# Reordering the per-tile steps of the last MoE expert loop on the Activation, Pool and Tensor engines

A Trainium2 kernel in raw Bass, reviewed for correctness before it was run.

## The reference

~~~python
import numpy as np
import jax
import jax.numpy as jnp
def _softmax(x, axis=-1):
    return jax.nn.softmax(x, axis=axis)
def _gelu(x):
    return jax.nn.gelu(x, approximate=True)
def _silu(x):
    return jax.nn.silu(x)
def _sigmoid(x):
    return jax.nn.sigmoid(x)
def _layernorm(x, axis=-1, eps=1e-05):
    m = jnp.mean(x, axis=axis, keepdims=True)
    v = jnp.var(x, axis=axis, keepdims=True)
    return (x - m) / jnp.sqrt(v + eps)
def _scatter_add(tgt, idx, src, axis=0):
    return tgt.at[idx].add(src)
def _segment_sum(src, seg, n):
    return jax.ops.segment_sum(src, seg, n)
kernel_name = 'mk_gnn_ffn_d2_gnn_r16_70a71f'
def setup_inputs(seed: int=0):
    np.random.seed(seed)
    _w = jnp.asarray
    def _rec_inputs():
        import jax
        import jax.numpy as jnp
        _gk = jax.random.key(seed)
        x = -0.0003713 + 1 * jax.random.normal(jax.random.fold_in(_gk, 1), (6250, 256), jnp.float32)
        src = jax.random.randint(jax.random.fold_in(_gk, 2), (100000,), 0, 6250, jnp.int32)
        dst = jnp.minimum((6250 * jax.random.uniform(jax.random.fold_in(_gk, 3), (100000,)) ** 2.0).astype(jnp.int32), 99999)
        _o = jnp.argsort(dst, stable=True)
        src = src[_o]
        dst = dst[_o]
        edge_attr_64 = 0.000189758 + 1.00013 * jax.random.normal(jax.random.fold_in(_gk, 12), (100000, 64), jnp.float32)
        return (x, src, dst, edge_attr_64)
    x, src, dst, edge_attr_64 = _rec_inputs()
    def _L0_gnn_setup():
        import jax, jax.numpy as jnp
        import numpy as np
        N_NODES = 3125
        N_EDGES = 50000
        NODE_IN = 256
        EDGE_OUT = 64
        GLOBAL_IN = 128
        NODE_OUT = 256
        HIDDEN = 512
        N_GRAPHS = 64
        key = jax.random.key(seed)
        ks = jax.random.split(key, 8)
        x = jax.random.normal(ks[0], (N_NODES, NODE_IN), dtype=jnp.float32)
        edge_index = jax.random.randint(ks[1], (2, N_EDGES), 0, N_NODES, dtype=jnp.int64)
        edge_attr = jax.random.normal(ks[2], (N_EDGES, EDGE_OUT), dtype=jnp.float32)
        u = jax.random.normal(ks[3], (N_GRAPHS, GLOBAL_IN), dtype=jnp.float32)
        batch = jnp.sort(jax.random.randint(ks[4], (N_NODES,), 0, N_GRAPHS, dtype=jnp.int64))
        in_dim = NODE_IN + EDGE_OUT + GLOBAL_IN
        b1s = 1.0 / np.sqrt(in_dim)
        b2s = 1.0 / np.sqrt(HIDDEN)
        W1 = jax.random.uniform(ks[5], (in_dim, HIDDEN), dtype=jnp.float32, minval=-b1s, maxval=b1s)
        b1 = jnp.zeros((HIDDEN,), dtype=jnp.float32)
        W2 = jax.random.uniform(ks[6], (HIDDEN, NODE_OUT), dtype=jnp.float32, minval=-b2s, maxval=b2s)
        b2 = jnp.zeros((NODE_OUT,), dtype=jnp.float32)
        return {'x': x, 'edge_index': edge_index, 'edge_attr': edge_attr, 'u': u, 'batch': batch, 'W1': W1, 'b1': b1, 'W2': W2, 'b2': b2}
    _L0_gnn_all = _L0_gnn_setup()
    _L0_gnn_in = {k: v for k, v in _L0_gnn_all.items() if k in ('u', 'W1', 'b1', 'W2', 'b2')}
    del _L0_gnn_all
    def _L0_ffn_setup():
        import math
        import jax, jax.numpy as jnp
        import numpy as np
        CAPACITY_FACTOR = 1.25
        TOP_K = 2
        LN_EPS = 1e-05
        def _layer_norm(x, gamma, beta):
            mu = jnp.mean(x, axis=-1, keepdims=True)
            var = jnp.var(x, axis=-1, keepdims=True)
            return (x - mu) * jax.lax.rsqrt(var + LN_EPS) * gamma + beta
        key = jax.random.key(seed)
        ks = jax.random.split(key, 4)
        B, S, D, F, E = (8, 256, 256, 512, 8)
        x = jax.random.normal(ks[0], (B, S, D), dtype=jnp.float32)
        Wr = jax.random.normal(ks[1], (D, E), dtype=jnp.float32) / np.sqrt(D)
        br = jnp.zeros((E,), jnp.float32)
        W1 = jax.random.normal(ks[2], (E, D, F), dtype=jnp.float32) / np.sqrt(D)
        b1 = jnp.zeros((E, F), jnp.float32)
        W2 = jax.random.normal(ks[3], (E, F, D), dtype=jnp.float32) / np.sqrt(F)
        b2 = jnp.zeros((E, D), jnp.float32)
        gamma = jnp.ones((D,), jnp.float32)
        beta = jnp.zeros((D,), jnp.float32)
        return {'x': x, 'Wr': Wr, 'br': br, 'W1': W1, 'b1': b1, 'W2': W2, 'b2': b2, 'gamma': gamma, 'beta': beta}
    _L0_ffn_all = _L0_ffn_setup()
    _L0_ffn_in = {k: v for k, v in _L0_ffn_all.items() if k in ('Wr', 'br', 'W1', 'b1', 'W2', 'b2', 'gamma', 'beta')}
    del _L0_ffn_all
    def _L1_gnn_setup():
        import jax, jax.numpy as jnp
        import numpy as np
        N_NODES = 3125
        key = jax.random.key(seed)
        k1, k2, k3 = jax.random.split(key, 3)
        x = jax.random.normal(k1, (N_NODES, 256), dtype=jnp.float32)
        W = jax.random.normal(k2, (256, 256), dtype=jnp.float32) * (1.0 / np.sqrt(256))
        edge_index = jax.random.randint(k3, (2, 100000), 0, N_NODES, dtype=jnp.int64)
        return {'x': x, 'W': W, 'edge_index': edge_index}
    _L1_gnn_all = _L1_gnn_setup()
    _L1_gnn_in = {k: v for k, v in _L1_gnn_all.items() if k in ('W',)}
    del _L1_gnn_all
    def _L1_ffn_setup():
        import math
        import jax, jax.numpy as jnp
        import numpy as np
        CAPACITY_FACTOR = 1.25
        key = jax.random.key(seed)
        ks = jax.random.split(key, 5)
        B, L, D, F, E = (8, 512, 256, 1024, 8)
        h = jax.random.normal(ks[0], (B, L, D), dtype=jnp.float32)
        gate_w = jax.random.normal(ks[1], (D, E), dtype=jnp.float32) * 0.02
        gate_b = jnp.zeros((E,), dtype=jnp.float32)
        w1 = jax.random.normal(ks[2], (E, D, F), dtype=jnp.float32) * (1.0 / math.sqrt(D))
        b1 = jnp.zeros((E, F), dtype=jnp.float32)
        w2 = jax.random.normal(ks[3], (E, F, D), dtype=jnp.float32) * (1.0 / math.sqrt(F))
        b2 = jnp.zeros((E, D), dtype=jnp.float32)
        return {'h': h, 'gate_w': gate_w, 'gate_b': gate_b, 'w1': w1, 'b1': b1, 'w2': w2, 'b2': b2}
    _L1_ffn_all = _L1_ffn_setup()
    _L1_ffn_in = {k: v for k, v in _L1_ffn_all.items() if k in ('gate_w', 'gate_b', 'w1', 'b1', 'w2', 'b2')}
    del _L1_ffn_all
    return {'x': x, 'src': src, 'dst': dst, 'edge_attr_64': edge_attr_64, 'L0_gnn_u': _L0_gnn_in['u'], 'L0_gnn_W1': _L0_gnn_in['W1'], 'L0_gnn_b1': _L0_gnn_in['b1'], 'L0_gnn_W2': _L0_gnn_in['W2'], 'L0_gnn_b2': _L0_gnn_in['b2'], 'L0_ffn_Wr': _L0_ffn_in['Wr'], 'L0_ffn_br': _L0_ffn_in['br'], 'L0_ffn_W1': _L0_ffn_in['W1'], 'L0_ffn_b1': _L0_ffn_in['b1'], 'L0_ffn_W2': _L0_ffn_in['W2'], 'L0_ffn_b2': _L0_ffn_in['b2'], 'L0_ffn_gamma': _L0_ffn_in['gamma'], 'L0_ffn_beta': _L0_ffn_in['beta'], 'L1_gnn_W': _L1_gnn_in['W'], 'L1_ffn_gate_w': _L1_ffn_in['gate_w'], 'L1_ffn_gate_b': _L1_ffn_in['gate_b'], 'L1_ffn_w1': _L1_ffn_in['w1'], 'L1_ffn_b1': _L1_ffn_in['b1'], 'L1_ffn_w2': _L1_ffn_in['w2'], 'L1_ffn_b2': _L1_ffn_in['b2']}
def reference(x, src, dst, edge_attr_64, L0_gnn_u, L0_gnn_W1, L0_gnn_b1, L0_gnn_W2, L0_gnn_b2, L0_ffn_Wr, L0_ffn_br, L0_ffn_W1, L0_ffn_b1, L0_ffn_W2, L0_ffn_b2, L0_ffn_gamma, L0_ffn_beta, L1_gnn_W, L1_ffn_gate_w, L1_ffn_gate_b, L1_ffn_w1, L1_ffn_b1, L1_ffn_w2, L1_ffn_b2):
    import jax
    import jax.numpy as jnp
    def _L0_gnn_ref(x, edge_index, edge_attr, u, batch, W1, b1, W2, b2):
        import jax, jax.numpy as jnp
        import numpy as np
        N_NODES = 3125
        N_EDGES = 50000
        NODE_IN = 256
        EDGE_OUT = 64
        GLOBAL_IN = 128
        NODE_OUT = 256
        HIDDEN = 512
        N_GRAPHS = 64
        n = x.shape[0]
        src = edge_index[0]
        sums = jax.ops.segment_sum(edge_attr, src, num_segments=n)
        counts = jax.ops.segment_sum(jnp.ones((edge_attr.shape[0],), edge_attr.dtype), src, num_segments=n)
        edge_attr_agg = sums / jnp.maximum(counts, 1.0)[:, None]
        u_expanded = u[batch]
        combined = jnp.concatenate([x, edge_attr_agg, u_expanded], axis=1)
        h = jax.nn.relu(combined @ W1 + b1)
        return h @ W2 + b2
    def _L0_ffn_ref(x, Wr, br, W1, b1, W2, b2, gamma, beta):
        import math
        import jax, jax.numpy as jnp
        import numpy as np
        CAPACITY_FACTOR = 1.25
        TOP_K = 2
        LN_EPS = 1e-05
        def _layer_norm(x, gamma, beta):
            mu = jnp.mean(x, axis=-1, keepdims=True)
            var = jnp.var(x, axis=-1, keepdims=True)
            return (x - mu) * jax.lax.rsqrt(var + LN_EPS) * gamma + beta
        B, S, D = x.shape
        E = Wr.shape[1]
        N = B * S
        K = TOP_K
        logits = jnp.mean(x, axis=1) @ Wr + br
        routing_weights = jax.nn.softmax(logits, axis=-1)
        capacity = float(math.ceil(N * CAPACITY_FACTOR / E))
        expected_loads = routing_weights.sum(axis=0) * (N / B)
        scale = jnp.where(expected_loads > capacity, capacity / expected_loads, 1.0)
        routing_weights = jax.nn.softmax(routing_weights * scale, axis=-1)
        rw_tok = jnp.broadcast_to(routing_weights[:, None, :], (B, S, E)).reshape(N, E)
        top_w, top_i = jax.lax.top_k(rw_tok, K)
        top_w = jax.nn.softmax(top_w, axis=-1)
        xf = x.reshape(N, D)
        h = jax.nn.gelu(jnp.einsum('nd,edf->enf', xf, W1) + b1[:, None, :], approximate=False)
        y = jnp.einsum('enf,efd->end', h, W2) + b2[:, None, :]
        w_dense = jnp.zeros((N, E), x.dtype).at[jnp.arange(N)[:, None], top_i].add(top_w)
        out = jnp.einsum('ne,end->nd', w_dense, y).reshape(B, S, D)
        out = _layer_norm(out + x, gamma, beta)
        return out
    def _L1_gnn_ref(x, W, edge_index):
        import jax, jax.numpy as jnp
        import numpy as np
        N_NODES = 3125
        N = x.shape[0]
        src, dst = (edge_index[0], edge_index[1])
        h = x @ W
        deg = jax.ops.segment_sum(jnp.ones_like(dst, dtype=h.dtype), dst, num_segments=N)
        deg_inv_sqrt = jnp.where(deg > 0, jax.lax.rsqrt(jnp.maximum(deg, 1)), 0.0)
        norm = deg_inv_sqrt[src] * deg_inv_sqrt[dst]
        msgs = h[src] * norm[:, None]
        out = jax.ops.segment_sum(msgs, dst, num_segments=N)
        return out
    def _L1_ffn_ref(h, gate_w, gate_b, w1, b1, w2, b2):
        import math
        import jax, jax.numpy as jnp
        import numpy as np
        CAPACITY_FACTOR = 1.25
        B, L, D = h.shape
        E = gate_w.shape[1]
        T = B * L
        C = max(1, math.ceil(CAPACITY_FACTOR * T / E))
        x = h.reshape(T, D)
        logits = x @ gate_w + gate_b
        probs = jax.nn.softmax(logits, axis=-1)
        idx = jnp.argmax(probs, axis=-1)
        prb = jnp.take_along_axis(probs, idx[:, None], axis=1)[:, 0]
        one_hot = jax.nn.one_hot(idx, E, dtype=jnp.float32)
        pos = (jnp.cumsum(one_hot, axis=0) * one_hot).sum(-1).astype(jnp.int32) - 1
        kept = pos < C
        pos_safe = jnp.where(kept, pos, C)
        buf = jnp.zeros((E, C, D), dtype=h.dtype).at[idx, pos_safe].set(x, mode='drop')
        hmid = jax.nn.relu(jnp.einsum('ecd,edf->ecf', buf, w1) + b1[:, None, :])
        ybuf = jnp.einsum('ecf,efd->ecd', hmid, w2) + b2[:, None, :]
        pos_g = jnp.minimum(pos, C - 1)
        y_tok = ybuf[idx, pos_g] * (prb * kept)[:, None]
        y = y_tok.reshape(B, L, D)
        y = jnp.nan_to_num(y, nan=0.0, posinf=10000.0, neginf=-10000.0)
        return y
    edge_index = jnp.stack([src, dst])
    batch0 = jnp.zeros((6250,), jnp.int32)
    x = x + _L0_gnn_ref(_layernorm(x, axis=-1), edge_index, edge_attr_64, L0_gnn_u, batch0, L0_gnn_W1, L0_gnn_b1, L0_gnn_W2, L0_gnn_b2)
    x = x + _L0_ffn_ref(_layernorm(x, axis=-1)[None], L0_ffn_Wr, L0_ffn_br, L0_ffn_W1, L0_ffn_b1, L0_ffn_W2, L0_ffn_b2, L0_ffn_gamma, L0_ffn_beta)[0]
    x = x + _L1_gnn_ref(_layernorm(x, axis=-1), L1_gnn_W, edge_index)
    x = x + _L1_ffn_ref(_layernorm(x, axis=-1)[None], L1_ffn_gate_w, L1_ffn_gate_b, L1_ffn_w1, L1_ffn_b1, L1_ffn_w2, L1_ffn_b2)[0]
    return x
_drawn_inputs = setup_inputs
def setup_inputs(seed=0):
    import zlib
    import numpy as np
    out = dict(_drawn_inputs(seed))
    spreads = {'L0_gnn_b1': (0.0, 0.1),
     'L0_gnn_b2': (0.0, 0.1),
     'L0_ffn_br': (0.0, 0.8),
     'L0_ffn_b1': (0.0, 0.306),
     'L0_ffn_b2': (0.0, 0.1),
     'L0_ffn_gamma': (1.0, 0.2),
     'L0_ffn_beta': (0.0, 0.1),
     'L1_ffn_gate_b': (0.0, 0.1),
     'L1_ffn_b1': (0.0, 0.8),
     'L1_ffn_b2': (0.0, 0.8)}
    factors = {}
    for name, (base, spread) in spreads.items():
        noise = np.random.default_rng([zlib.crc32(name.encode()), seed]).standard_normal(out[name].shape)
        drawn = base * np.exp(spread * noise) if base else spread * noise
        out[name] = jnp.asarray(drawn.astype(out[name].dtype))
    for name, factor in factors.items():
        out[name] = (out[name] * factor).astype(out[name].dtype)
    return out
~~~

## The kernel before

This version passed the check below.

Parts that the change does not touch are left out, as marked.

~~~python
import concourse.bass as bass
from concourse import mybir
from contextlib import ExitStack
NODES, EDGES, D, DE, DG = 6250, 100000, 256, 64, 128
P = 125
T, ET = NODES // P, EDGES // P
GT = 2
G, N = T // GT, GT * P
EB = 10
B = ET // EB
K = 5
HID0, HID1, HID2 = 512, 512, 1024
E, CAP = 8, 977
SLOTS = 1000
ST = SLOTS // P
HB = B // 2
CB = (4, 12, 8, 8, 8, 20, 12, 8)
CFIRST = tuple(sum(CB[:c]) for c in range(len(CB)))
CLAST = tuple(CFIRST[c] + CB[c] - 1 for c in range(len(CB)))
GA = 14
BR = 128
TB = -(-NODES // BR)
CG = tuple(-(-((EB * P * n + TB * (BR - 1)) // BR) // GA) for n in CB)
GFIRST = tuple(sum(CG[:c]) for c in range(len(CB)))
NGA = sum(CG)
CW = DE + 1
RW = CW + 2
PB = 7
ND = 5
DB = CFIRST[ND]
CAPS = (2, 3, 2, 2, 2)
RANGES = ((288, (0, 1), 0), (352, (2,), 0), (464, (3,), 0), (304, (4,), 0), (304, (4,), 304))
SPAN = (288, 288, 352, 464, 608)
FIRST_OF = (0, 0, 2, 3, 4)
KT = GA * sum(CG)
KD = GA * sum(CG[:ND]) + max(CAPS)
FARM = 131072.0
WN = 96
HB0 = 2 * DB
NHB = 2 * B - HB0
NB = NODES + 128
MADD = tuple((r, c) for r in range(len(RANGES)) for c in RANGES[r][1])
WP = GA // 2
NV = 4
NS = 4
FAR = 65536.0
ROOT_AT = 20
XH_AT = 30
A2_AT = 42
WEIGHTS_AT = 28
ZHALF = 7
CT = ET // G
ZSEM = (0, 1, 2, 2, 3, 3, 4, 4)
HW = EB // 2
MEAN, RSTD, PROB = range(D, D + 3)
XW = D + 3
EPS = 1e-5
FMAX = 3.4028234663852886e38
# ... lines 59 to 89 left out
def build(nc, a, out):
    f32, f32r, bf16, i32, u32 = mybir.dt.float32, mybir.dt.float32r, mybir.dt.bfloat16, mybir.dt.int32, mybir.dt.uint32
    ALU, ACT, AX = mybir.AluOpType, mybir.ActivationFunctionType, mybir.AxisListType.X
    ctx = ExitStack()
    with ctx:
        def sb(name, shape, dt=f32):
            return ctx.enter_context(nc.sbuf_tensor(name, shape, dt))
        def sem(name):
            return ctx.enter_context(nc.semaphore(name))
# ... lines 99 to 102 left out
        def dram(name, rows, cols):
            return nc.dram_tensor(name, (rows, cols), f32, kind="Internal").ap()
        sorted_rows = [dram(f"sorted{c}", CG[c] * GA * BR, RW) for c in range(len(CB))]
        node_sum = [dram(f"node_sum{k}", NODES + P, D) for k in range(K)]
        hid_x = nc.dram_tensor("hid_x", (G, 128, 4 * N), f32, kind="Internal").ap()
# ... lines 108 to 111 left out
        sorted_ends = nc.dram_tensor("sorted_ends", (BR, 2, KD), f32, kind="Internal").ap()
# ... lines 113 to 127 left out
        KEPT = 3 * ET
# ... lines 129 to 185 left out
        ps = ctx.enter_context(nc.psum_tensor("ps", [128, 8, 512], f32))
# ... lines 187 to 192 left out
        SL = SL.rearrange("p (t q) -> p t q", t=EB)
        rowb = rowb.bitcast(i32).rearrange("p (s t q) -> p s t q", s=2, t=EB)
        S = S.rearrange("p (s t q) -> p s t q", s=2, t=EB)
# ... lines 196 to 309 left out
        XE = -(-2 * ST * XW // 8) * 8
# ... lines 311 to 388 left out
        QN = E * ST // GT
        QE = ST // GT
        HALF = (2, 3, 6, 7)
        HALF0 = (2, 3, 6, 1)
        def chunk_of(b):
            return max(c for c in range(len(CB)) if CFIRST[c] <= b)
        def of_expert(e, es, j):
            return (e, es, j) if j < QE else (e + 1, 1 - es, j - QE)
        def weight_piece(k, w1_, w2_):
            return w1_[:, k, :] if k < 2 else w2_[:, 4 * (k - 2):4 * (k - 1), :]
        block = ctx.enter_context(nc.Block())
        @block.sync
        def _(sp):
# ... lines 402 to 523 left out
            def load_expert(e, s=None):
# ... lines 525 to 528 left out
                else:
                    sp.wait_ge(s_y5, (e - 1) * QE)
                sp.dma_start(w1E[:, s], a["L1_ffn_w1"][bass.ds(e, 1)].rearrange("a (c p) f -> p (a c) f", p=128)).then_inc(s_wE[s], 16)
                sp.dma_start(w2E[:, s], a["L1_ffn_w2"][bass.ds(e, 1)].rearrange("a (c p) d -> p (a c) d", p=128)).then_inc(s_wE[s], 16)
# ... lines 533 to 540 left out
        def _(act):
# ... lines 542 to 730 left out
                act.wait_ge(s_adj, ADJ + q + 12 * i + 1)
                if not (isinstance(i, int) and q + 12 * i < 2):
                    act.wait_ge(s_prod, PROD + q + 12 * i - 1)
                act.activation(adj[:, s, 0:w], ps[:, 2 + s, 0:w], ACT.Copy).then_inc(s_adje, 1)
            def copy_turn(r, i):
                for m in range(4):
                    for k in range(3 * m, 3 * m + 3):
                        adjacency_copy(r, r * TB + k + 1, i)
                    hb = r * 16 + i * 4 + m + 2
                    if not (isinstance(hb, int) and hb + 1 >= NHB):
                        sources(hb + 1, (m + 3) % 4, r * 4 + i + (m + 3) // 4)
                    if not (isinstance(hb, int) and hb >= NHB):
                        select_nodes(hb, (m + 2) % 4)
            def in_order_copies():
                for hb in range(3):
                    sources(hb, hb, 0)
                select_nodes(0, 0)
                select_nodes(1, 1)
                for r in range(len(RANGES)):
                    adjacency_copy(r, r * TB, 0)
                    turns(act, r, copy_turn)
            def msg_copy(b, s=None):
                s = b % 2 if s is None else s
                act.wait_ge(s_mmm, b + 1)
                if not (isinstance(b, int) and b < 2):
                    for k in range(K):
                        act.wait_ge(s_mt[k], 16 * EB // K * (b - 1))
                act.activation(ms[:, s].rearrange("p (h t) d -> p h (t d)", h=5), ps[0:P, 0:5, :], ACT.Copy).then_inc(s_mcp, 1)
            act.wait_ge(s_sched, 1)
            act.wait_ge(s_back, 64)
            with act.If_eq(act.to_reg(act.value_load(in_order[0:1, 0:1], min_val=0, max_val=1)), 1):
                in_order_copies()
            with act.Else():
                act.wait_ge(s_branch, 1)
                z2 = hT[0:P, 0, :, :].rearrange("p m n -> p (m n)")
                for k in range(K):
                    for c in range(8):
                        act.dma_start(node_sum[k].rearrange("(p t) d -> p (t d)", p=P)[:, c * 1632:(c + 1) * 1632], z2[:, 0:1632]).then_inc(s_fzd, 16)
                in_turns(act, steps, msg_copy, B, 2, 2, 2)
                act.wait_ge(s_fzd, 16 * 8 * K)
            def gate_copy(g, s=None):
                s = g % 2 if s is None else s
                act.wait_ge(s_t3, g + 1)
                act.activation(xTg[:, s], ps[:, s, 0:2 * N].rearrange("p (c n) -> p c n", c=2), ACT.Copy).then_inc(s_t3e, 1)
            in_turns(act, steps, gate_copy, G, 4, 3, 2)
            act.wait_ge(s_gate, 1)
            act.activation(gate[:, 1, :], gate[:, 1, :], ACT.Exp).then_inc(s_e1x, 1)
            def split_weights(e, es, k):
                act.activation(weight_piece(k, w1_hi[es], w2_hi[es]), weight_piece(k, w1E[:, es], w2E[:, es]), ACT.Copy).then_inc(s_whi, 1)
            def T5_hi(q, s):
                act.wait_ge(s_t5, q + 1)
                act.activation(xT_hi[:, s], ps[:, s, 0:2 * N].rearrange("p (c n) -> p c n", c=2), ACT.Copy).then_inc(s_t5hi, 1)
            def hidden5(q, s, es):
                fixed = isinstance(q, int)
                def hi(i):
                    act.wait_ge(s_h5e, q * 4 + (i + 1))
                    act.activation(h_hi[:, s, 2 * i:2 * i + 2, :], h_whole[:, 2 * i:2 * i + 2, :], ACT.Copy).then_inc(s_hhi, 1)
                if not (fixed and q < 2):
                    act.wait_ge(s_o5, q - 1)
                for i in range(4):
                    if not (fixed and q == 0):
                        act.wait_ge(s_hlo, q * 4 + (i - 3))
                    act.wait_ge(s_h5, q * 4 + (i + 1))
                    for m in (2 * i, 2 * i + 1):
                        i_ = act.activation(h_whole[:, m, :], ps[:, HALF[i], m % 2 * N:(m % 2 + 1) * N], ACT.Relu, bias=b1E[:, es, m:m + 1])
                    i_.then_inc(s_h5e, 1)
                    if i:
                        hi(i - 1)
                hi(3)
            def expert(e, es=None):
                last = isinstance(e, int) and e == E - 1
                es = e % 2 if es is None else es
                for j in range(QE):
                    q, s = e * QE + j, j % 2
                    if not (last and j >= QE - 2):
                        T5_hi(q + 2, s)
                    if not (last and j == QE - 1):
                        hidden5(q + 1, 1 - s, of_expert(e, es, j + 1)[1])
                    if j >= 2 and not last:
                        act.wait_ge(s_wE[1 - es], uses(e + 1, 1 - es, 64))
                        for k in range(2 * j - 4, 2 * j - 2):
                            split_weights(e + 1, 1 - es, k)
            act.wait_ge(s_base, 16 * G)
            for i in range(2):
                act.wait_ge(s_rows[i], 16 * ((G + 1 - i) // 2))
            act.wait_ge(s_wE[0], 64)
            for k in range(4):
                split_weights(0, 0, k)
            T5_hi(0, 0)
            T5_hi(1, 1)
            hidden5(0, 0, 0)
            in_turns(act, steps, expert, E, 2, 2, 2)
        @block.gpsimd
        def _(pool):
            steps = Steps()
            nc.gpsimd.memset(ident[:, :], 0.0).then_inc(s_pool, steps.up())
            nc.gpsimd.memset(not_first[:, :], 0.0).then_inc(s_pool, steps.up())
            nc.gpsimd.memset(before[:, :], 0.0).then_inc(s_pool, steps.up())
            nc.gpsimd.memset(ones[:, :], 1.0).then_inc(s_pool, steps.up())
            nc.gpsimd.memset(neg_half[:, :], -0.5).then_inc(s_pool, steps.up())
            for k in range(NV):
                nc.gpsimd.memset(va[k][:, :, DE:CW], 1.0).then_inc(s_pool, steps.up())
            nc.gpsimd.iota(iota_i[:, :], [[1, 2 * P]], base=0, channel_multiplier=0).then_inc(s_pool, steps.up())
            pool.wait_ge(s_pool, steps.value())
            nc.gpsimd.affine_select(out=ident[:, :], in_=ident[:, :], compare_op=ALU.not_equal, fill=1.0, base=0,
                                    pattern=[[-1, 128]], channel_multiplier=1).then_inc(s_pool, steps.up())
            nc.gpsimd.affine_select(out=before[:, :], in_=before[:, :], compare_op=ALU.is_ge, fill=1.0, base=0,
                                    pattern=[[-1, P]], channel_multiplier=1).then_inc(s_pool, steps.up())
            nc.gpsimd.affine_select(out=not_first[:, :], in_=not_first[:, :], compare_op=ALU.is_ge, fill=1.0, base=0,
                                    pattern=[[1, P]], channel_multiplier=-1).then_inc(s_pool, steps.up())
            nc.gpsimd.tensor_copy(iota_f[:, :], iota_i[:, :]).then_inc(s_pool, steps.up())
            nc.gpsimd.tensor_copy(hi_iota[:, :], iota_i[0:P, 0:T]).then_inc(s_pool, steps.up())
            nc.gpsimd.tensor_copy(e_iota[:, :], iota_i[0:P, 0:E]).then_inc(s_pool, steps.up())
            pool.wait_ge(s_pool, steps.value())
            nc.gpsimd.iota(iota_i[:, 0:T], [[P, T]], base=0, channel_multiplier=1).then_inc(s_pool, steps.up())
            pool.wait_ge(s_pool, steps.value())
            nc.gpsimd.tensor_copy(n_iota[:, :], iota_i[0:P, 0:T]).then_inc(s_pool, steps.up())
            nc.gpsimd.tensor_scalar(spare[:, :], iota_i[0:P, 0:1], float(NODES), None, ALU.add).then_inc(s_const, 1)
            def put_rows(b, k, c):
                pool.wait_ge(s_va[k], b * 4 + (16 - 4 * k))
                pool.wait_ge(s_col, b + 1)
                pool.nop(nofuse=True)
                for i in range(EB):
                    nc.gpsimd.indirect_dma_start(sorted_rows[c], bass.IndirectOffsetOnAxis(to_row[k][:, i:i + 1], 0), va[k][:, i, :], None).then_inc(s_put[k], 16)
            def put_blocks(c, first, last):
                with pool.Fori(first // NV, last // NV) as i:
                    for k in range(NV):
                        put_rows(i * NV + k, k, c)
            def root(ready, done, n, out_, in_):
                pool.wait_ge(ready, n)
                nc.gpsimd.tensor_tensor(out_, in_, neg_half[:, 0:in_.shape[1]], ALU.pow).then_inc(done, 1)
            for c in range(len(CB)):
                pool.wait_ge(s_zreg[ZSEM[c]], 16 * sum(CG[k] for k in range(len(CB)) if ZSEM[k] == ZSEM[c]))
                if CB[c] == NV:
                    for k in range(NV):
                        put_rows(CFIRST[c] + k, k, c)
                elif CFIRST[c] < ROOT_AT <= CLAST[c]:
                    put_blocks(c, CFIRST[c], ROOT_AT)
                    root(s_v0, s_r0, 1, rstd1[:, :], rstd1[:, :])
                    put_blocks(c, ROOT_AT, CLAST[c] + 1)
                else:
                    put_blocks(c, CFIRST[c], CLAST[c] + 1)
            pool.wait_ge(s_deg, 1)
            nc.gpsimd.tensor_tensor(dis[:, :], deg[:, :], neg_half[:, :], ALU.pow).then_inc(s_pool, steps.up())
            pool.wait_ge(s_pool, steps.value())
            nc.gpsimd.tensor_tensor(dis[:, :], dis[:, :], has[:, :], ALU.mult).then_inc(s_dis, 1)
            def mlp_roots(g, s=None):
                s = g % 2 if s is None else s
                root(s_v1, s_r1, g + 1, rstd1[:, bass.ds(g * GT, GT)], var2[:, s, :])
            in_turns(pool, steps, mlp_roots, G, 0, 3, 2)
            def hidden0_lo(g, s, quarters):
                for i in quarters:
# ... lines 883 to 893 left out
                if not (fixed and g == G - 1):
                    hidden0_lo(g + 1, 1 - s, range(4))
                if not (fixed and g == 0):
                    root(s_v2, s_r2, g, rstd2[:, 1 - s, :], var2[:, 1 - s, :])
                if not (fixed and g < 2):
                    h_lo_part(g - 2)
            hidden0_lo(0, 0, range(4))
            in_turns(pool, steps, ffn0, G, 2, 3, 2)
            root(s_vB, s_rB, G, rstd[:, (G - 1) % 2, :], var[:, (G - 1) % 2, :])
            root(s_v2, s_r2, G, rstd2[:, (G - 1) % 2, :], var2[:, (G - 1) % 2, :])
            h_lo_part(G - 2)
            h_lo_part(G - 1)
            for k in range(2):
                pool.wait_ge(s_hw[k], 16 * G)
            def gather_in_order(hb, s=None):
                s = hb % 4 if s is None else s
                pool.wait_ge(s_idx, hb + 1)
                if not (isinstance(hb, int) and hb < 4):
                    pool.wait_ge(s_pair, hb - 3)
                pool.nop(nofuse=True)
                for i in range(HW):
                    nc.gpsimd.indirect_dma_start(mg4[:, s, i, :], None, h_rows, bass.IndirectOffsetOnAxis(idx4[:, s, i:i + 1], 0)).then_inc(s_gk[s], 16)
            def gather(b, s):
                pool.wait_ge(s_dsel, b + 1)
                if not (isinstance(b, int) and b < 2):
                    pool.wait_ge(s_mmm, b - 1)
                pool.nop(nofuse=True)
                for i in range(EB):
                    nc.gpsimd.indirect_dma_start(mg[:, s, i, :], None, h_rows, bass.IndirectOffsetOnAxis(idx_a[:, s, i:i + 1], 0)).then_inc(s_gk[2 * s + i // HW], 16)
            def messages(b, s=None):
                s = b % 2 if s is None else s
                if not (isinstance(b, int) and b == B - 1):
                    gather(b + 1, 1 - s)
                pool.wait_ge(s_mcp, b + 1)
                for i in range(EB):
                    k = i % K
                    if not (isinstance(b, int) and b == 0 and i < K):
                        pool.wait_ge(s_mt[k], b * (16 * EB // K) + 16 * (i // K))
                    pool.nop(nofuse=True)
                    nc.gpsimd.indirect_dma_start(node_sum[k], bass.IndirectOffsetOnAxis(idx_b[:, s, i:i + 1], 0),
                                                 ms[:, s, i, :], None, compute_op=ALU.add).then_inc(s_mt[k], 16)
            with pool.If_eq(pool.to_reg(pool.value_load(in_order[0:1, 0:1], min_val=0, max_val=1)), 1):
                in_turns(pool, steps, gather_in_order, NHB, 4, 4, 4)
            with pool.Else():
                pool.wait_ge(s_fzd, 16 * 8 * K)
                gather(0, 0)
                in_turns(pool, steps, messages, B, 2, 2, 2)
            def gate_roots(g, s=None):
                s = g % 2 if s is None else s
                root(s_v3, s_r3, g + 1, row3[:, bass.ds(g * GT, GT), 1:2].rearrange("p t a -> p (t a)"), var[:, s, :])
            in_turns(pool, steps, gate_roots, G, 2, 3, 2)
            def hidden_lo(q, s):
                if not (isinstance(q, int) and q < 2):
                    pool.wait_ge(s_o5, q - 1)
                for i in range(4):
                    m = slice(2 * i, 2 * i + 2)
                    pool.wait_ge(s_hhi, q * 4 + (i + 1))
                    nc.gpsimd.tensor_tensor(h_lo[:, s, m, :], h_whole[:, m, :], h_hi[:, s, m, :].bitcast(f32), ALU.subtract).then_inc(s_hlo, 1)
            def scatter_results(q, es, j):
                pool.wait_ge(s_y5, q + 1)
                pool.nop(nofuse=True)
                for t in range(GT):
                    nc.gpsimd.indirect_dma_start(out, bass.IndirectOffsetOnAxis(out_idx[:, es, GT * j + t:GT * j + t + 1], 0), yb[:, j % 2, t, :],
                                                 None, bounds_check=NODES - 1, oob_is_err=False).then_inc(s_sc[j % 2], 16)
            def gather_rows(es, j):
                for t in range(GT * j, GT * (j + 1)):
                    nc.gpsimd.indirect_dma_start(xe[:, es, t, :], None, x3_rows, bass.IndirectOffsetOnAxis(from_idx[:, es, t:t + 1], 0)).then_inc(s_xe[j % 2], 16)
            def expert(e, es=None):
                fixed = isinstance(e, int)
                es = e % 2 if es is None else es
                for j in range(QE):
                    q, s = e * QE + j, j % 2
                    if not (fixed and e == E - 1 and j == QE - 1):
                        hidden_lo(q + 1, 1 - s)
                    if not (fixed and q == 0):
                        scatter_results(q - 1, es if j else 1 - es, j - 1 if j else QE - 1)
                    if not (fixed and e == E - 1):
                        if j == 0:
                            pool.wait_ge(s_from, e + 2)
                            pool.nop(nofuse=True)
                        gather_rows(1 - es, j)
            for i in range(2):
                pool.wait_ge(s_rows[i], 16 * ((G + 1 - i) // 2))
            pool.wait_ge(s_prob, 16)
            pool.wait_ge(s_from, 1)
            pool.nop(nofuse=True)
            for j in range(QE):
                if j >= 2:
                    pool.wait_ge(s_xe[j % 2], 16 * GT)
                    pool.nop(nofuse=True)
                gather_rows(0, j)
            pool.wait_ge(s_base, 16 * G)
            hidden_lo(0, 0)
            in_turns(pool, steps, expert, E, 2, 2, 2)
            scatter_results(QN - 1, (E - 1) % 2, QE - 1)
        @block.vector
        def _(dve):
            v = nc.vector
            st = Steps(s_dve)
            unsorted = Steps(s_dvf)
            def settle(c=st):
                dve.wait_ge(c.sem, c.value())
            def settle_fixed():
                settle()
                dve.nop(nofuse=True)
            v.memset(z, 0.0).then_inc(s_start, 1)
            v.memset(bk_ends[:, 0:1], 0.0).then_inc(s_dve, st.up())
            v.memset(bk_ge[:, 2 * P:], 1.0).then_inc(s_dve, st.up())
            def high_low(hi_, lo_, whole, quo_i_, quo_w_):
                v.tensor_scalar(quo_i_, whole, 1.0 / P, None, ALU.mult).then_inc(s_dve, st.up())
                settle()
                v.tensor_copy(hi_, quo_i_).then_inc(s_dve, st.up())
                settle()
                v.scalar_tensor_tensor(lo_, hi_, -float(P), whole, ALU.mult, ALU.add).then_inc(s_dve, st.up())
                settle()
                for sign, op, bound in ((-1.0, ALU.is_lt, 0.0), (1.0, ALU.is_ge, float(P))):
                    v.tensor_scalar(quo_w_, lo_, bound, sign, op, ALU.mult).then_inc(s_dve, st.up())
                    settle()
                    v.tensor_tensor(hi_, hi_, quo_w_, ALU.add).then_inc(s_dve, st.up())
                    v.scalar_tensor_tensor(lo_, quo_w_, -float(P), lo_, ALU.mult, ALU.add).then_inc(s_dve, st.up())
                    settle()
            def positions(c):
                n, nt = EB * CB[c], GA * CG[c]
                cols = slice(CFIRST[c] * EB, (CLAST[c] + 1) * EB)
                hot = bk_hot[:, 0:TB * n].rearrange("p (h i) -> p h i", h=TB)
                count = bk_count[:, 0:TB * n].rearrange("p (h i) -> p h i", h=TB)
                total, full, rest, tiles, rows, starts = (bk_one[:, i:i + 1] for i in range(6))
                part, tile_ = quo_i[:, 0:n], quo_w[:, 0:n]
                dve.wait_ge(s_src[min(c, 1)], 16 * (len(CB) + ND - 2) if c else 32)
                if c < ND:
                    v.tensor_scalar(dst_p[:, cols], dst_i[:, cols], 1.0, None, ALU.add).then_inc(s_dve, st.up())
                v.tensor_scalar(part, src_i[:, cols], 7, None, ALU.logical_shift_right).then_inc(s_dve, st.up())
                v.tensor_scalar(tile_.bitcast(i32), src_i[:, cols], BR - 1, None, ALU.bitwise_and).then_inc(s_dve, st.up())
                settle()
                v.tensor_copy(src_hi[:, 0:n], part).then_inc(s_dve, st.up())
                v.tensor_copy(src_lo[:, cols], tile_.bitcast(i32)).then_inc(s_dve, st.up())
                settle()
                v.tensor_tensor(hot, hi_near[:, 0:TB].unsqueeze(2).to_broadcast([P, TB, n]), src_hi[:, 0:n].unsqueeze(1).to_broadcast([P, TB, n]),
                                ALU.is_equal).then_inc(s_dve, st.up())
                settle()
                run = 2048 // n
                for h in range(0, TB, run):
                    k = min(run, TB - h) * n
                    ranks = ps[0:P, 0:4, :].rearrange("p b q -> p (b q)")[:, 0:k]
                    v.tensor_tensor_scan(ranks, one_near.to_broadcast([P, k]), bk_hot[:, h * n:h * n + k], bk_ends[:, h:h + 1] if h else 0.0,
                                         ALU.mult, ALU.add).then_inc(s_dve, st.up())
                    settle()
                    v.tensor_copy(bk_ends[:, h + 1:h + 1 + k // n], ranks.rearrange("p (h i) -> p h i", i=n)[:, :, n - 1:n].rearrange("p h a -> p (h a)")).then_inc(s_dve, st.up())
                    v.scalar_tensor_tensor(bk_count[:, h * n:h * n + k], bk_hot[:, h * n:h * n + k], FAR, ranks, ALU.mult, ALU.add).then_inc(s_dve, st.up())
                    settle()
                v.tensor_tensor(bk_cnt, bk_ends[:, 1:TB + 1], bk_ends[:, 0:TB], ALU.subtract).then_inc(s_hist, 1)
                dve.wait_ge(s_histp, 3 * c + 1)
                v.tensor_copy(total, ps[0:TB, 4, 0:1]).then_inc(s_dve, st.up())
                settle()
                v.tensor_scalar(quo_i[0:TB, 0:1], total, 1.0 / BR, None, ALU.mult).then_inc(s_dve, st.up())
                settle()
# ... lines 1050 to 1140 left out
            settle()
            for first, last, span in [(CFIRST[c], CLAST[c] + 1, SPAN[c]) for c in range(ND)] + [(DB, B, WN)]:
                n = slice(first * EB, last * EB)
                v.scalar_tensor_tensor(hits[1][:, n], not_dst[:, n], -float(span), hits[0][:, n], ALU.is_gt, ALU.mult).then_inc(s_dve, st.up())
            settle()
# ... lines 1146 to 1374 left out
            RELS = tuple(TB * sum(len(RANGES[k][1]) for k in range(r)) for r in range(len(RANGES)))
# ... lines 1376 to 1591 left out
            def expert_out(e, es=None):
                fixed = isinstance(e, int)
                es = e % 2 if es is None else es
                for j in range(QE):
                    s = j % 2
                    q = e * QE + j
                    y, r = yb[:, s], nanw
                    last = fixed and e == E - 1
                    if j == 0:
                        v.tensor_copy(out_idx[:, es, :], slot_to[:, bass.ds(e * ST, ST)]).then_inc(s_dve, st.up())
                        settle()
                        if not last:
                            v.tensor_copy(from_idx[:, 1 - es, :], slot_from[:, bass.ds((e + 1) * ST, ST)]).then_inc(s_from, 1)
                    if not (last and j >= QE - 2):
                        T5_lo(q + 2, s)
                    if not (last and j >= QE - 3):
                        _, es3, j3 = of_expert(e, es, j + 3)
                        dve.wait_ge(s_xe[1 - s], uses(q + 3, 1 - s, 16 * GT))
                        slot_rows(q + 3, 1 - s, es3, j3)
                    if j >= 2 and not last:
                        for k in range(2 * j - 4, 2 * j - 2):
                            split_weights(e + 1, 1 - es, k)
# ... lines 1614 to 1646 left out
        def _(pe):
# ... lines 1648 to 1718 left out
            def bucket_sums(g, s=None):
# ... lines 1720 to 1723 left out
                for i in range(GA):
                    o_ = pe.snap(pairs[i // 2] >> 12 if i % 2 else pairs[i // 2] & 4095)
                    o_ = nc.s_assert_within(o_, 0, 7 * 512, skip_runtime_bounds_check_because="a bucket's place is at most that of the last")
                    i_ = mm(banks[:, bass.ds(o_, CW)], node_hot[:, s % 2, i, :], rows2[:, s, i, 0:CW], start=False, stop=True, skip_group_check=True)
                i_.then_inc(s_a2, 1)
# ... lines 1729 to 1860 left out
            def adjacency(r, q, i):
# ... lines 1862 to 1868 left out
                i_.then_inc(s_adj, 1)
            def products(r, q, i, first=False, last=False):
                w, s, slot = RANGES[r][0], q % 2, q % 3
                pe.wait_ge(s_adje, ADJE + q + 12 * i + 1)
                pe.wait_ge(s_hin[slot], HIN[slot] + 16 * (q // 3 + 1) + 64 * i)
                for c in range(2):
                    for k in range(2):
                        i_ = mm(ps[:, c, 0:w], h_in_r[:, slot, k, c * 128:(c + 1) * 128], adj[:, s, 0:w], start=(first and k == 0), stop=(last and k == 1))
                i_.then_inc(s_prod, 1)
            def sum_turn(r, i):
# ... lines 1879 to 1884 left out
            def in_order_sums():
                for r in range(len(RANGES)):
# ... lines 1887 to 1889 left out
                    turns(pe, r, sum_turn)
                    products(r, r * TB + TB - 1, 0, last=True)
            def sums_T(g, s):
                if g >= 2:
# ... lines 1894 to 1914 left out
            with pe.Else():
                msg_sums(0, 0, 1, first=True)
                msg_sums(1, 1, 1)
                with pe.Fori(1, B // 2) as i:
                    msg_sums(i * 2, 0, i + 1)
                    msg_sums(i * 2 + 1, 1, i + 1)
                pe.wait_ge(s_mcp, B)
            def T3(g, s):
                pe.wait_ge(s_x3, g + 1)
                if not (isinstance(g, int) and g < 2):
                    pe.wait_ge(s_t3e, g - 1)
                for t in range(GT):
                    for c in range(2):
                        i_ = tr(ps[:, s, c * N + t * P:c * N + (t + 1) * P], xh[:, s, t, c * 128:(c + 1) * 128], ident[0:P, 0:P])
                i_.then_inc(s_t3, 1)
            def gate_mm(g):
                s = g % 2
                if g < G - 1:
                    T3(g + 1, 1 - s)
                pe.wait_ge(s_t3e, g + 1)
                for t in range(GT):
                    for c in range(2):
                        i_ = mm(ps[0:P, 6, (g * GT + t) * E:(g * GT + t + 1) * E], xTg[:, s, c, t * P:(t + 1) * P], gw[:, c, :], start=(c == 0), stop=(c == 1))
                i_.then_inc(s_l3, 1)
            T3(0, 0)
            for g in range(G):
                gate_mm(g)
            pe.wait_ge(s_gate, 3)
            mm(ps[0:P, 2, 0:T * E], before[:, :], gate[:, 5, :], start=True, stop=True)
            mm(ps[0:P, 3, 0:T * E], ones[:, :], gate[:, 5, :], start=True, stop=True).then_inc(s_grk, 1)
            for c in range(T // EB):
                pe.wait_ge(s_hot, c + 1)
                for i in range(EB):
                    i_ = mm(ps[0:P, 4, 0:E * ST], lo_hot[:, c % 2, i, :], hi_hot[:, c % 2, i, :],
                            start=(c == 0 and i == 0), stop=(c == T // EB - 1 and i == EB - 1))
                i_.then_inc(s_grk, 1)
            def T5(q, s):
                pe.wait_ge(s_xn, q + 1)
                if not (isinstance(q, int) and q < 2):
                    pe.wait_ge(s_t5lo, q - 1)
                for t in range(GT):
                    for c in range(2):
                        i_ = tr(ps[:, s, c * N + t * P:c * N + (t + 1) * P], xh[:, s, t, c * 128:(c + 1) * 128], ident[0:P, 0:P])
                i_.then_inc(s_t5, 1)
            def hidden5(q, s, es):
                pe.wait_ge(s_t5lo, q + 1)
                for i in range(4):
                    if not (isinstance(q, int) and q == 0):
                        pe.wait_ge(s_h5e, q * 4 + (i - 3))
                    for m in (2 * i, 2 * i + 1):
                        f = slice(m * 128, (m + 1) * 128)
                        for c in range(2):
                            o_ = ps[:, HALF[i], m % 2 * N:(m % 2 + 1) * N]
                            mm(o_, w1_hi[es][:, c, f], xT_hi[:, s, c, :], start=(c == 0), stop=False)
                            mm(o_, w1_hi[es][:, c, f], xT_lo[:, s, c, :], start=False, stop=False)
                            i_ = mm(o_, w1_lo[:, es, c, f], xT_hi[:, s, c, :], start=False, stop=(c == 1))
                    i_.then_inc(s_h5, 1)
            def out5(q, s, es):
                pe.wait_ge(s_hhi, q * 4 + 4)
                pe.wait_ge(s_hlo, q * 4 + 4)
                if not (isinstance(q, int) and q < 2):
                    pe.wait_ge(s_o5e, q - 1)
                for t in range(GT):
                    rows, o_ = slice(t * P, (t + 1) * P), ps[0:P, 4 + s, t * D:(t + 1) * D]
                    for m in range(8):
                        mm(o_, h_hi[:, s, m, rows], w2_hi[es][:, m, :], start=(m == 0), stop=False)
                        mm(o_, h_hi[:, s, m, rows], w2_lo[:, es, m, :], start=False, stop=False)
                        i_ = mm(o_, h_lo[:, s, m, rows], w2_hi[es][:, m, :], start=False, stop=(m == 7))
                i_.then_inc(s_o5, 1)
            def expert(e, es=None):
                last = isinstance(e, int) and e == E - 1
                es = e % 2 if es is None else es
                for j in range(QE):
                    q, s = e * QE + j, j % 2
                    if not (last and j >= QE - 2):
                        T5(q + 2, s)
                    if not (last and j == QE - 1):
                        if j == QE - 1:
                            pe.wait_ge(s_wlo, e * 4 + 6)
                        hidden5(q + 1, 1 - s, of_expert(e, es, j + 1)[1])
                    if j == 0:
                        pe.wait_ge(s_wlo, e * 4 + 4)
                    out5(q, s, es)
            T5(0, 0)
            T5(1, 1)
            pe.wait_ge(s_wlo, 2)
            hidden5(0, 0, 0)
            in_turns(pe, steps, expert, E, 2, 2, 2)
_INS = ["x", "src", "dst", "edge_attr_64", "L0_gnn_u", "L0_gnn_W1", "L0_gnn_b1", "L0_gnn_W2", "L0_gnn_b2", "L0_ffn_Wr",
        "L0_ffn_br", "L0_ffn_W1", "L0_ffn_b1", "L0_ffn_W2", "L0_ffn_b2", "L0_ffn_gamma", "L0_ffn_beta", "L1_gnn_W",
        "L1_ffn_gate_w", "L1_ffn_gate_b", "L1_ffn_w1", "L1_ffn_b1", "L1_ffn_w2", "L1_ffn_b2"]
def kernel(**inputs):
    import numpy as np
    import concourse.bacc as bacc
    from concourse import mybir as mb
    from concourse.bass_utils import run_bass_kernel_spmd as run
    nc = bacc.Bacc("TRN2", target_bir_lowering=False, num_devices=1)
    arrays, aps = {}, {}
    for name in _INS:
        v = np.ascontiguousarray(inputs[name])
        arrays[f"in_{name}"] = v
        aps[name] = nc.dram_tensor(f"in_{name}", v.shape, mb.dt.from_np(v.dtype), kind="ExternalInput").ap()
    out = nc.dram_tensor("out_0", (NODES, D), mb.dt.float32, kind="ExternalOutput").ap()
    build(nc, aps, out)
    return run(nc, [arrays], core_ids=[0]).results[0]["out_0"]
~~~

## The change

The last FFN runs eight experts of four row tiles each in a software pipeline across all engines. The change puts the hidden layer of tile `q + 1` ahead of the transpose of tile `q + 2` on PE, and ahead of the matching copy on ACT, so the critical matmul chain starts sooner. On Pool it issues the gather of the next expert's rows before the scatter of the previous tile's results, so the gathers need not wait for the output stage. The work done and every semaphore total stay the same.

~~~diff
--- before.py
+++ after.py
@@ -801,12 +801,12 @@
                 last = isinstance(e, int) and e == E - 1
                 es = e % 2 if es is None else es
                 for j in range(QE):
                     q, s = e * QE + j, j % 2
+                    if not (last and j == QE - 1):
+                        hidden5(q + 1, 1 - s, of_expert(e, es, j + 1)[1])
                     if not (last and j >= QE - 2):
                         T5_hi(q + 2, s)
-                    if not (last and j == QE - 1):
-                        hidden5(q + 1, 1 - s, of_expert(e, es, j + 1)[1])
                     if j >= 2 and not last:
                         act.wait_ge(s_wE[1 - es], uses(e + 1, 1 - es, 64))
                         for k in range(2 * j - 4, 2 * j - 2):
                             split_weights(e + 1, 1 - es, k)
@@ -964,15 +964,15 @@
                 for j in range(QE):
                     q, s = e * QE + j, j % 2
                     if not (fixed and e == E - 1 and j == QE - 1):
                         hidden_lo(q + 1, 1 - s)
-                    if not (fixed and q == 0):
-                        scatter_results(q - 1, es if j else 1 - es, j - 1 if j else QE - 1)
                     if not (fixed and e == E - 1):
                         if j == 0:
                             pool.wait_ge(s_from, e + 2)
                             pool.nop(nofuse=True)
                         gather_rows(1 - es, j)
+                    if not (fixed and q == 0):
+                        scatter_results(q - 1, es if j else 1 - es, j - 1 if j else QE - 1)
             for i in range(2):
                 pool.wait_ge(s_rows[i], 16 * ((G + 1 - i) // 2))
             pool.wait_ge(s_prob, 16)
             pool.wait_ge(s_from, 1)
@@ -1985,14 +1985,14 @@
                 last = isinstance(e, int) and e == E - 1
                 es = e % 2 if es is None else es
                 for j in range(QE):
                     q, s = e * QE + j, j % 2
-                    if not (last and j >= QE - 2):
-                        T5(q + 2, s)
                     if not (last and j == QE - 1):
                         if j == QE - 1:
                             pe.wait_ge(s_wlo, e * 4 + 6)
                         hidden5(q + 1, 1 - s, of_expert(e, es, j + 1)[1])
+                    if not (last and j >= QE - 2):
+                        T5(q + 2, s)
                     if j == 0:
                         pe.wait_ge(s_wlo, e * 4 + 4)
                     out5(q, s, es)
             T5(0, 0)
~~~

## The check

The check is the build for the chip, then a run in the instruction-level simulator with its race detector on. The run must end, and the outputs must be finite and agree with the reference within bounds. The ways it can end:

A. it passes
B. a data race: two accesses to the same memory (SBUF, PSUM or DRAM) that nothing orders, a PSUM bank conflict among them
C. a semaphore race: a wait that different increments can meet, or an increment or clear that is not ordered with a wait and can change what the wait sees
D. deadlock or hang: instructions wait on each other for ever, whether the build finds the cycle, the simulator stops, or the run times out
E. NaN or inf turns up in an output or on the way
F. wrong values: finite, but they differ from the reference by more than the check allows
G. a read of memory that was never written or still holds another tile's data, or an access out of bounds
H. the build refuses the kernel: no space, an operand or instruction that the hardware rules do not allow, or a check of the builder such as low-precision accumulation
I. the chip stops the program with an error

## The review, before the run

Here QE = 4, GT = 2, and q = 4e + j.

**Deadlock.** No cycle was found.
- PE `hidden5(q+1)` needs `s_t5lo >= q+2`, which DVE gives in trip q-1.
- `T5(q+2)` needs `slot_rows(q+2)`, also from DVE trip q-1.
- ACT `T5_hi(q+2)` follows both.
- At j = 0 Pool waits `s_from >= e+2` before scattering tile 4e-1. DVE raises it at the top of trip 4e, and the earlier scatters it needs are already issued.

**PSUM.** Transposes use banks 0/1, the hidden layer 2, 3, 6, 7, and the output 4/5. `T5(q+2)` still waits `s_t5lo >= q+1`, so bank s has been read. Safe.

**`xT_hi[:, s]`.** `T5_hi(q+2)` overwrites what `hidden5(q)` read. PE still issues `hidden5(q)` before `T5(q+2)`, so `s_t5` orders it. Safe.

**Weights and biases.** ACT's `split_weights` still follows a wait on a later `hidden5`. The next expert's `b1E` is covered by the `s_wE` wait at j = 2. `s_wlo` at j = 3 still precedes the next expert's hidden layer. Safe.

**`xe` bytes and `from_idx`.** The j = 0 wait on `s_from` follows DVE trip 4e-1, hence all reads of the old expert's half. Safe.

**`out_idx`, `yb`, `s_sc`.** The order among scatters is unchanged, and each still waits `s_y5`. Safe, assuming the hidden output lines wait `s_sc` per slot.

**`s_xe[j % 2]` deserves the least trust.** Two semaphores serve four gather groups per expert, each group adding 32. The Trainium skill's "DMA: Bandwidth & Descriptors" says that when two DMAs in flight share a semaphore, a wait for the first can be met by the second's increments. The prologue respects this: `if j >= 2: pool.wait_ge(s_xe[j % 2], 16 * GT)`. Inside `expert` there is no such wait, so the order must come from elsewhere.

Take e = 0, j = 1:
- Pool issues `gather_rows(1, 1)`, raising `s_xe[1]` from 64 to 96.
- The previous group on that semaphore is gather (0, 3), from 32 to 64.
- Its only waiter is DVE in trip 0: `dve.wait_ge(s_xe[1 - s], uses(q + 3, 1 - s, 16 * GT))`, value 64, after `T5_lo(2)`.

Before the change, two paths told Pool that this wait had passed:
- `scatter_results(0)` waited `s_y5 >= 1`, which DVE raises after that wait.
- PE ran `T5(3)`, which needs `slot_rows(3)`, ahead of `hidden5(2)`, which feeds `hidden_lo(2)`.

The change removes both. The gather now precedes the scatter, and `hidden5(2)` precedes `T5(3)`. The remaining path is:
- `hidden_lo(2)` needs `s_hhi` from ACT `hidden5(2)`;
- that needs PE `hidden5(2)`, which needs `s_t5lo >= 3`;
- that is `T5_lo(2)`, just before DVE's `s_xe` wait.

`s_o5 >= 1` only reaches `out5(0)` after `T5(2)`, hence `slot_rows(2)`. `s_from >= 2` is earlier still. Nothing orders completion of gather (0, 3) before gather (1, 1) starts to increment. The value 64 can therefore be reached with some of (0, 3) missing.

j = 2 has the same hole. Gather (e+1, 2) shares `s_xe[0]` with (e+1, 0), which DVE awaits in trip 4e+1 after `T5_lo(4e+3)`.

j = 3 is saved by `s_wlo >= e*4+6`, because DVE's split in trip 4e+2 follows its `s_xe[1]` wait. j = 0 is saved by `s_from`.

**Numerics, shapes, bounds.** Unchanged. In the simulator's timing the older gather has probably landed, so values would likely be right; the detector is what should object.

Chances: A 17, B 6, C 71, D 3, E 0.5, F 1, G 0.5, H 0.5, I 0.5.

Forecast: C

## The result

The version failed with a semaphore race.

~~~text
SemaphoreRace: Pool (I-8745) increments semaphore 235:slot_rows_in1 from 64 to 80 and is not ordered after DVE (I-19841)'s wait for it >= 64, which can be met by Pool (I-8705) (incremented it to 48), Pool (I-8708) (incremented it to 64) and also by Pool (I-8708) (incremented it to 64) and this update: on hardware the wait may pass after either.
~~~

## The repair

A later version passed the same check. Against the failing version:

~~~diff
--- before.py
+++ after.py
@@ -962,19 +962,20 @@
                 fixed = isinstance(e, int)
                 es = e % 2 if es is None else es
                 for j in range(QE):
                     q, s = e * QE + j, j % 2
                     if not (fixed and e == E - 1 and j == QE - 1):
                         hidden_lo(q + 1, 1 - s)
                     if not (fixed and e == E - 1):
                         if j == 0:
                             pool.wait_ge(s_from, e + 2)
-                            pool.nop(nofuse=True)
+                        pool.wait_ge(s_xn, q + 3)
+                        pool.nop(nofuse=True)
                         gather_rows(1 - es, j)
                     if not (fixed and q == 0):
                         scatter_results(q - 1, es if j else 1 - es, j - 1 if j else QE - 1)
             for i in range(2):
                 pool.wait_ge(s_rows[i], 16 * ((G + 1 - i) // 2))
             pool.wait_ge(s_prob, 16)
             pool.wait_ge(s_from, 1)
             pool.nop(nofuse=True)
             for j in range(QE):
~~~

## Why

**The fault.** Pool's `gather_rows` raises `s_xe[j % 2]` by 16 for each of GT = 2 row sets, so each gather group adds 32. On `s_xe[1]`, group (0, 1) takes it to 32, (0, 3) to 48 and 64, and the first DMA of (1, 1) to 80. The tool gives 48, 64 and 80, which fits these counts, and by its name `slot_rows_in1` is `s_xe[1]`. I-8705 and I-8708 are the two DMAs of (0, 3), and I-8745 is the first of (1, 1), issued in Pool's trip e = 0, j = 1.

The wait for 64 is DVE's `dve.wait_ge(s_xe[1 - s], uses(q + 3, 1 - s, 16 * GT))` in trip q = 0, ahead of `slot_rows(3)`. If (1, 1) can be in flight before this wait has passed, its increments can stand in for missing ones of (0, 3).

**What ordered the two before.** The old code held three orders that kept the gather of trip q = 1 behind that wait:
- On PE, `T5(3)` came ahead of `hidden5(2)`. `T5(3)` waits `s_xn >= 4`, the mark of `slot_rows(3)`.
- On ACT, `T5_hi(3)` came ahead of `hidden5(2)`. It waits `s_t5 >= 4`, so it follows `T5(3)`. Pool's `hidden_lo(2)` needs `s_hhi` from ACT's `hidden5(2)`.
- On Pool, `scatter_results(0)` came ahead of the gather. It waits `s_y5 >= 1`, a result of tile 0 that DVE reports late in trip 0; the line that raises it is left out.

Each hunk of the change removes one of these. By reading, any one left in place would have kept the order (not run). What remains is `hidden_lo(2)`, back through `hidden5(2)` to `s_t5lo >= 3`. That is `T5_lo(2)`, which DVE runs just before the wait in question. Nothing then ties the gather to the wait itself.

By the same reading j = 2 has the same hole on `s_xe[0]`. The message does not show it.

**The repair.** The line that cures it is `pool.wait_ge(s_xn, q + 3)`. Counting groups over all tiles, the gather in trip q is group q + 4, and the previous group on its semaphore is q + 2. PE's `pe.wait_ge(s_xn, q + 1)` in `T5(q)` shows that `s_xn` reaches q + 3 once the rows of tile q + 2 are prepared. By then DVE has passed its wait for that group.

In trip q = 1 the value is 4, so the wait for 64 has passed before 64 can become 80. In trip q = 2 it is 5, so the wait of `slot_rows(4)` on `s_xe[0]` has passed. This holds for every j. It is a true order taken from the consumer, not a way round the checker.

No new cycle appears: DVE prepares tile q + 2 in trip q - 1, from rows that Pool gathered in trip q - 2 or in its prologue. The repaired version passed.

The `if j == 0` wait on `s_from` is unchanged and guards `from_idx`. `pool.nop(nofuse=True)` moves behind the new wait and now runs for every j. It follows the pattern of the kernel's other waits before indirect DMAs, and the evidence does not settle whether it is needed. The repair keeps all three reorderings, so none of them had to be undone.

**Not settled.** The bodies of `slot_rows` and `uses`, and the line that raises `s_xn`, are left out; the counts above follow from their use. Whether the reordering gains time is not shown.

## On a chip

It could do harm: DVE could pass its wait with part of group (0, 3) still in flight and prepare stale or unwritten rows of `xe`. This rests on the Trainium skill's "DMA: Bandwidth & Descriptors", which reports stale partitions on trn2 when two DMAs in flight share a semaphore. No chip run is shown, and since (0, 3) is issued in the prologue, long before (1, 1), the window is probably rare.

## The review in hindsight

The forecast was right, down to the semaphore, the awaited value 64 and the trip e = 0, j = 1. The review's 96 is the total after both DMAs of the group; the tool names the first, from 64 to 80. The deciding step was to note that the prologue guards the shared semaphore with `pool.wait_ge(s_xe[j % 2], 16 * GT)` while `expert` has no such wait, and then to ask which indirect order had stood in for it.

One real flaw: the review says that before the change "two paths told Pool that this wait had passed". There were three. ACT also had `T5_hi(q + 2)` ahead of `hidden5`, and its wait on `s_t5` carried the same order; the ACT hunk removed it. Left out of the account, that hunk looks harmless, and a reader might take undoing the PE hunk or the Pool hunk to be the only way to restore the order. The ACT lines in the diff show the third path directly.

## What to carry to other kernels

When several DMA groups in flight share one semaphore and a wait names the count of an earlier group, not the total of all, find for each new group what proves that the previous group has landed in full (as the prologue's own wait on `s_xe` does) or that the wait for it has already passed. That proof may be only a side effect of the order of unrelated steps on other engines, so a reordering that leaves every count unchanged can remove it. If no direct wait exists, add one on a semaphore that the consumer raises after its wait, as the repair does with `s_xn`.
